# A change to a kernel

A Trainium2 kernel in raw Bass. Each change is traced through the code before it is run; then its result is given, and at the end why.

## The kernel

This version passes the check below. Parts that the changes do not touch are left out, as marked.

~~~python
from contextlib import ExitStack
import concourse.bass as bass
from concourse import mybir
F32 = mybir.dt.float32
ALU = mybir.AluOpType
ACT = mybir.ActivationFunctionType
B, C, L = 16, 192, 3136
CP, CJ = 96, 2
T, NC = 448, 7
EJ = 3
NS = 16
R = 12
CLAMP = 30.0
# ... lines 14 to 18 left out
T1 = T + 1
# ... lines 20 to 27 left out
DECAY, DUBANK, YBANK, WBANK = (0, 2), 4, 5, (6, 7)
class Waits:
    def __init__(self, e):
        self.e, self.at = e, {}
    def wait_ge(self, sem, value):
        if value > self.at.get(sem.num, 0):
            self.e.wait_ge(sem, value)
            self.at[sem.num] = value
def ch(c):
    return slice(c * T, (c + 1) * T)
def rev(ap, s):
    return ap[:, ::-1] if s else ap
def side_schedule():
# ... lines 41 to 51 left out
    def project(i, t, u):
        pe.append((t, "xp", i, 0))
        act.append((t + 0.9, "p1", i, 0))
        sp.append((t + 1.5, "cw", i, 0))
        for e in range(EJ):
            step_size(i, e, t + u[e])
        for G in range(4):
            r = PER * i - NP + 2 * G
            sp.append((max(r + 1, t + 2), "bl", i, G))
            sp.append((max(r + 3, t + 2.1), "cl", i, G))
    def gate(i, e, t):
# ... lines 63 to 106 left out
    for k, (t, name, i, e) in enumerate(plans[0]):
# ... lines 108 to 111 left out
        if t < 0:
            first = dict(used)
    return plans, jobs, first
class Steps:
    def __init__(self, plan):
        self.plan, self.next = plan, 0
    def due(self, g):
        while self.next < len(self.plan) and self.plan[self.next][0] < g + 1:
            self.next += 1
            yield self.plan[self.next - 1][1:]
# ... lines 122 to 124 left out
def build(nc, d, ctx):
    def sb(name, shape, dt=F32):
        return ctx.enter_context(nc.sbuf_tensor(name, shape, dt))
    def sem(name):
# ... lines 129 to 138 stand in the diff
    wout = sb("wout", [128, EJ, C])
    bxz = sb("bxz", [128, 3, EJ])
    xpw = [sb(f"xpw{s}", [128, EJ, 64]) for s in range(2)]
# ... lines 142 to 149 left out
    gs = sb("gs", [CP, 6, CJ])
    st = sb("st", [CP, CJ, NC, 6])
    eps = sb("eps", [128, 1])
    x1 = sb("x1", [CP, CJ, L])
    arena_n = 38656
    arena = sb("arena", [128, arena_n])
    ps = ctx.enter_context(nc.psum_tensor("ps", [128, 8, 512], F32))
    s_ld = [sem(f"x_loaded{c}") for c in range(NC)]
# ... lines 158 to 160 left out
    dd = nc.dram_tensor("taps", (2, 128, EJ, 4, 128), F32, kind="Internal").ap()
    yd = nc.dram_tensor("y_forward", (NC, 128, EJ, T), F32, kind="Internal").ap()
# ... lines 163 to 171 stand in the diff
        loads += [(xpw[s], d[f"xpw{s}"]), (wdt[s], d[f"wdt{s}"]), (Am[s], d[f"alog{s}"]),
                  (vece[s][:, 0:3, :], d[f"vece{s}"]), (tap[:, s, :], d[f"tap{s}"])]
    s_w = sem("weights_loaded")
    s_we = sem("weights_exp")
    s_wv = sem("weights_vec")
    s_wb = sem("weights_bias")
    s_wz, s_wg, s_wd = sem("zero_set"), sem("taps_built"), sem("taps_stored")
    all_w = 16 * len(loads)
    with nc.Block() as blk:
        @blk.sync
        def _(e):
            for dst, src in loads:
                e.dma_start(dst[:], src).then_inc(s_w, 16)
            for c in range(NC):
                e.dma_start(x1[:, :, ch(c)], x_of(d["x"], 0)[:, :, ch(c)]).then_inc(s_ld[c], 16)
# ... lines 187 to 190 left out
                e.dma_start(dd[s], diag[:, :, :, :]).then_inc(s_wd, 16)
                e.wait_ge(s_wd, 16 * (k + 2))
# ... lines 193 to 232 stand in the diff
                for j in range(EJ):
                    for k in range(4):
                        m = e.tensor_scalar(diag[:, j, k, :], ident[:, :], tap[:, s, 4 * j + k:4 * j + k + 1], None,
                                            ALU.mult, ALU.bypass)
                m.then_inc(s_wg, 1)
            for c in range(1, NC):
                e.wait_ge(s_ld[c], 16)
                for j in range(CJ):
                    e.bn_stats(st[:, j, c, :], x1[:, j, ch(c)])
        @blk.tensor
# ... lines 243 to 252 stand in the diff
                        m = e.matmul(ps[:, 1 + i, o:o + 1], wt[:, j, o * 128:(o + 1) * 128], vec1[:, b, j:j + 1],
                                     start=j == 0, stop=j == 1)
                    m.then_inc(s_wb, 1)
    class Norm:
        def __init__(self, ph, banks):
            self.v, self.t, self.a = sem(ph + "_stat_vec"), sem(ph + "_stat_sum"), sem(ph + "_stat_exp")
            self.pm, self.pv = (ps[0:CP, b, 0:CJ] for b in banks)
        def vector(self, e, w, base):
            w.wait_ge(self.t, 1)
            e.tensor_tensor(gs[:, 0, :], mv[:, :, 0], self.pm, ALU.subtract).then_inc(self.v, 1)
            w.wait_ge(self.v, base + 1)
            e.tensor_tensor(gs[:, 1, :], gs[:, 0, :], gs[:, 0, :], ALU.mult).then_inc(self.v, 1)
# ... lines 265 to 276 left out
        def scalar(self, e, w, base):
# ... lines 278 to 280 left out
            e.activation(gs[:, 4, :], gs[:, 3, :], ACT.Exp, scale=-0.5).then_inc(self.a, 1)
    at = [0]
    def take(*shape, parts=128):
        n = 1
        for s in shape:
            n *= s
        o = at[0]
        at[0] += n
        assert at[0] <= arena_n, at[0]
        v = arena[0:parts, o:o + n]
        if len(shape) == 2:
            v = v.rearrange("p (a b) -> p a b", a=shape[0])
# ... lines 293 to 335 stand in the diff
        w.wait_ge(b_ag, 2)
# ... lines 337 to 567 stand in the diff
    xc = take(NXC, T)
    dt = take(NDT, T)
    du = take(NDU, T)
# ... lines 571 to 581 left out
    tmp = gz[0:CP, :, :]
    plans, jobs, first = side_schedule()
# ... lines 584 to 604 left out
    def freed(w, name, i, e=0):
        _, b, k = jobs[name, i, e]
# ... lines 607 to 624 left out
    def layer1_tensor(e):
        w = Waits(e)
        n1.tensor(e, w, 0)
        steps = Steps(plan_pe)
        def job(name, i, k):
            _, b, n = jobs[name, i, k]
            w.wait_ge(c_wf[b], n)
            return ps[:, b, 0:T]
        def side(g):
            for name, i, k in steps.due(g):
                s, c = CHUNK[i]
                if name == "n1":
# ... lines 637 to 649 stand in the diff
                    o = job(name, i, k)
                    for j in range(CJ):
                        m = e.matmul(o, wx[:, j, k * 128:(k + 1) * 128], nrm[:, i % 2, j * T:j * T + T], start=j == 0,
# ... lines 653 to 693 left out
        for g in range(-2, Q + LAG):
# ... lines 695 to 710 left out
            side(g)
        side(Q + 200)
    def layer1_vector(e):
# ... lines 714 to 719 stand in the diff
                if name == "st":
                    w.wait_ge(s_ld[i], 16)
# ... lines 722 to 726 left out
                if name == "nc":
# ... lines 728 to 730 left out
                    e.tensor_tensor(o, o, ps[0:CP, b, 0:T], ALU.subtract).then_inc(c_nc, 1)
# ... lines 732 to 738 left out
                if name == "td":
# ... lines 740 to 742 left out
                    e.tensor_tensor(o, o, ps[:, b, 0:T], ALU.add).then_inc(c_wf[b], 1)
                if name == "ye":
# ... lines 745 to 749 left out
                    e.tensor_tensor(gy[:, k, :], gz[:, k, :], ps[:, YBANK, 0:T], ALU.mult).then_inc(c_yv, 1)
                if name == "ou":
# ... lines 752 to 758 stand in the diff
            w.wait_ge(c_dp, r + 1)
            w.wait_ge(s_bl[p // 2], 16 * (i + 1))
            w.wait_ge(c_sc, q - NB + 1)
            e.tensor_tensor(two(bb[:, q % NB, :]), ps[:, DUBANK, 0:T].unsqueeze(1).to_broadcast([128, 2, T]),
                            br[:, 2 * p:2 * p + 2, :], ALU.mult).then_inc(c_bv, 1)
        def scan(q):
# ... lines 765 to 781 left out
    def layer1_scalar(e):
# ... lines 783 to 785 left out
        steps = Steps(plan_act)
        def side(g):
            for name, i, k in steps.due(g):
                s, c = CHUNK[i]
                r = EJ * i + k
                if name == "ns":
# ... lines 792 to 795 left out
                    for j in range(CJ):
                        e.activation(nrm[:, i % 2, j * T:j * T + T], x1[:, j, ch(c)], ACT.Identity,
                                     scale=gs[:, 4, j:j + 1], bias=gs[:, 5, j:j + 1]).then_inc(c_ns, 1)
# ... lines 799 to 804 left out
                if name == "nr":
                    filled(w, "n2", i)
                    b = bank_of("n2", i)
                    rs = tmp[:, 2, :]
# ... lines 809 to 816 left out
                if name == "xe":
# ... lines 818 to 822 left out
                    e.activation(xh[i % 2][:, k, 3:T + 3], ps[:, b, 0:T], ACT.Identity,
                                 bias=bxz[:, 0, k:k + 1]).then_inc(c_wf[b], 1)
# ... lines 825 to 932 left out
    def layer1_pool(e):
# ... lines 934 to 936 left out
        steps = Steps(plan_pool)
        def side(g):
            for name, i, k in steps.due(g):
                r = EJ * i + k
                if name == "nm":
                    w.wait_ge(c_nr, i + 1)
                    freed(w, "n1", i)
                    for j in range(CJ):
                        o = nrm[:, i % 2, j * T:j * T + T]
                        e.tensor_tensor(o, o, tmp[:, 2, :], ALU.mult).then_inc(c_nm, 1)
                if name == "du":
                    freed(w, "t", i, k)
                    freed(w, "cv", i, k)
                    w.wait_ge(c_dp, r - NDU + 1)
                    w.wait_ge(c_bp, NP * (r - NDU + 1) - NV[NP * max(r - NDU + 1, 0)])
                    e.tensor_tensor(du[:, r % NDU, :], dt[:, r % NDT, :], xc[:, r % NXC, :],
                                    ALU.mult).then_inc(c_du, 1)
                if name == "g":
                    freed(w, "z", i, k)
                    e.tensor_tensor(gz[:, k, :], gz[:, k, :], zs[:, :], ALU.mult).then_inc(c_g, 1)
        def product(q):
            r, i, k, p, s = pair(q)
            w.wait_ge(c_du, r + 1)
            w.wait_ge(s_bl[p // 2], 16 * (i + 1))
            w.wait_ge(c_sc, q - NB + 1)
            e.tensor_tensor(two(bb[:, q % NB, :]), du[:, r % NDU, :].unsqueeze(1).to_broadcast([128, 2, T]),
                            br[:, 2 * p:2 * p + 2, :], ALU.mult).then_inc(c_bp, 1)
# ... lines 964 to 978 left out
    def layer1_sync(e, xnext, xout):
        w = Waits(e)
        for name, i, k in Steps(plan_sp).due(Q + 200):
# ... lines 982 to 1033 left out
            if name == "out":
                freed(w, "o", i, 0)
                freed(w, "o", i, 1)
                e.dma_start(xout[:, :, ch(c)], x1[:, :, ch(c)]).then_inc(s_out, 16)
                w.wait_ge(s_out, 16 * (i - NC + 1))
                e.dma_start(x1[:, :, ch(c)], xnext[:, :, ch(c)]).then_inc(s_ld[c], 16)
        w.wait_ge(s_out, 16 * NC)
        w.wait_ge(s_dg, 32)
    with nc.Fori(0, B) as b:
        xnext, xout = x_of(d["x"][1:B + 1], b), x_of(d["out"], b)
        with nc.Block() as blk:
            @blk.gpsimd
            def _(e):
# ... lines 1047 to 1052 stand in the diff
        with nc.Block() as blk:
            @blk.sync
            def _(e):
# ... lines 1056 to 1060 left out
    with nc.Block() as blk:
        @blk.sync
        def _(e):
            for k in s_ld:
                e.wait_ge(k, 16)
def kernel(**inputs):
# ... lines 1067 to 1070 left out
    l0, l1 = "L0_conv_", "L1_conv_"
    def wt(a, p):
        t = a.T
# ... lines 1074 to 1089 stand in the diff
    }
    for s, sfx in enumerate("fb"):
# ... lines 1092 to 1109 left out
~~~

## The check

Each version is built for the chip and then run in the instruction-level simulator with its race detector on. The run must end, and the outputs must be finite and agree with the reference within bounds. A version can fail by a data race, a semaphore race, a deadlock, NaN or inf, wrong values, a read of memory that it has not written, or a refusal by the build. The simulator fills memory that was never written with NaN and refuses most reads of bytes that still belong to an earlier tile.

## Change 1, to the kernel above

~~~diff
--- before.py
+++ after.py
@@ -129,10 +129,14 @@
         return ctx.enter_context(nc.semaphore(name))
     ident = sb("ident", [128, 128])
     grp = sb("grp", [CP, CP])
-    ones = sb("ones", [CP, CP])
-    cen = sb("cen", [CP, 2, CP])
-    w0 = {m: sb("w0" + m, [CP, CJ, C]) for m in "kvro"}
-    vec0 = sb("vec0", [CP, 8, CJ])
+    ones = sb("ones", [128, 128])
+    w0 = sb("w0", [CP, CJ, 3 * C])
+    wo = [sb(f"wo{k}", [128, C]) for k in range(2)]
+    lnv = sb("lnv", [128, 2, 2])
+    wuv = sb("wuv", [128, 2, 4])
+    outb = sb("outb", [CP, CJ])
+    bout = sb("bout", [CP, CJ])
+    half = sb("half", [128, 1])
     wx = sb("wx", [CP, CJ, 384])
     wz = sb("wz", [CP, CJ, 384])
     vec1 = sb("vec1", [CP, 4, CJ])
@@ -163,9 +167,9 @@
     def x_of(x, b):
         return x[bass.ds(b, 1)].rearrange("o (j p) n -> p (o j) n", p=CP)
     loads = [
-        (ident, d["c_ident"]), (grp, d["c_grp"]), (ones, d["c_ones"]), (cen, d["c_cen"]),
-        (w0["k"], d["wk"]), (w0["v"], d["wv"]), (w0["r"], d["wr"]), (w0["o"], d["wo"]),
-        (vec0[:, 0:4, :], d["vec0"]), (vec0[:, 7:8, :], d["b_out"]),
+        (ident, d["c_ident"]), (grp, d["c_grp"]), (ones, d["c_ones"]),
+        (w0[:, :, 0:C], d["wk"]), (w0[:, :, C:2 * C], d["wv"]), (w0[:, :, 2 * C:3 * C], d["wr"]),
+        (wo[0], d["wo0"]), (wo[1], d["wo1"]), (lnv, d["lnv"]), (wuv[:, :, 0:2], d["wuv"]), (bout, d["b_out"]),
         (wx, d["wx"]), (wz, d["wz"]), (vec1, d["vec1"]), (wout, d["wout"]),
     ]
     for s in range(2):
@@ -193,40 +197,39 @@
         @blk.scalar
         def _(e):
             e.wait_ge(s_w, all_w)
-            e.activation(vec0[:, 4, :], vec0[:, 2, :], ACT.Exp).then_inc(s_we, 1)
+            e.activation(wuv[:, :, 2], wuv[:, :, 0], ACT.Exp).then_inc(s_we, 1)
             for s in range(2):
                 e.activation(Am[s][:, :, :], Am[s][:, :, :], ACT.Exp).then_inc(s_we, 1)
             e.wait_ge(s_wv, 3)
-            e.activation(vec0[:, 5, :], vec0[:, 5, :], ACT.Exp).then_inc(s_we, 1)
+            e.activation(wuv[:, :, 3], wuv[:, :, 3], ACT.Exp).then_inc(s_we, 1)
         @blk.vector
         def _(e):
             e.wait_ge(s_w, all_w)
             e.wait_ge(s_we, 1)
-            e.tensor_scalar(vec0[:, 4, :], vec0[:, 4, :], -1.0, None, ALU.mult, ALU.bypass).then_inc(s_wv, 1)
+            e.tensor_scalar(wuv[:, :, 2], wuv[:, :, 2], -1.0, None, ALU.mult, ALU.bypass).then_inc(s_wv, 1)
             e.wait_ge(s_wv, 1)
-            e.tensor_tensor(vec0[:, 5, :], vec0[:, 4, :], vec0[:, 3, :], ALU.add).then_inc(s_wv, 1)
+            e.tensor_tensor(wuv[:, :, 3], wuv[:, :, 2], wuv[:, :, 1], ALU.add).then_inc(s_wv, 1)
             e.wait_ge(s_wv, 2)
-            e.tensor_scalar(vec0[:, 5, :], vec0[:, 5, :], 40.0, None, ALU.min, ALU.bypass).then_inc(s_wv, 1)
+            e.tensor_scalar(wuv[:, :, 3], wuv[:, :, 3], 40.0, None, ALU.min, ALU.bypass).then_inc(s_wv, 1)
             e.wait_ge(s_we, 4)
-            e.tensor_scalar(vec0[:, 5, :], vec0[:, 5, :], -1.0, None, ALU.add, ALU.bypass)
+            e.tensor_scalar(wuv[:, :, 3], wuv[:, :, 3], -1.0, None, ALU.add, ALU.bypass)
             e.wait_ge(s_wb, 8)
-            e.tensor_copy(vec0[:, 6, :], ps[0:CP, 0, 0:CJ])
+            e.tensor_copy(outb[:, :], ps[0:CP, 0, 0:CJ])
             e.tensor_copy(bxz[:, 0, :], ps[:, 1, 0:EJ])
             e.tensor_copy(bxz[:, 1, :], ps[:, 2, 0:EJ])
             e.tensor_scalar(bxz[:, 2, :], ps[:, 2, 0:EJ], CLAMP, None, ALU.add, ALU.bypass)
             for j in range(CJ):
-                e.tensor_scalar(w0["o"][:, j, :], w0["o"][:, j, :], vec0[:, 0, j:j + 1], None, ALU.mult, ALU.bypass)
+                e.tensor_scalar(wo[j][:, :], wo[j][:, :], lnv[:, 0, j:j + 1], -1.0, ALU.mult, ALU.mult)
                 e.tensor_scalar(wx[:, j, :], wx[:, j, :], vec1[:, 0, j:j + 1], None, ALU.mult, ALU.bypass)
                 e.tensor_scalar(wz[:, j, :], wz[:, j, :], vec1[:, 2, j:j + 1], None, ALU.mult, ALU.bypass)
             e.memset(eps[:, :], 1e-5)
+            e.memset(half[:, :], -0.6931471805599453)
             for s in range(2):
                 e.tensor_scalar(Am[s][:, :, :], Am[s][:, :, :], -1.0, None, ALU.mult, ALU.bypass)
                 e.tensor_scalar(vece[s][:, 3, :], vece[s][:, 0, :], CLAMP, None, ALU.add, ALU.bypass)
                 for j in range(EJ):
                     e.tensor_scalar(skipd[:, s, j, :], ident[:, :], vece[s][:, 2, j:j + 1], None, ALU.mult, ALU.bypass)
             e.memset(zero[:, :, :], 0.0).then_inc(s_wz, 1)
-            for b in DECAY:
-                e.memset(ps[:, b, T:T1], 0.0)
             for s in (1, 0):
                 if not s:
                     e.wait_ge(s_wd, 32)
@@ -243,10 +246,9 @@
         def _(e):
             e.wait_ge(s_w, all_w)
             for o in range(CJ):
-                for j in range(CJ):
-                    m = e.matmul(ps[0:CP, 0, o:o + 1], w0["o"][:, j, o * CP:(o + 1) * CP], vec0[:, 1, j:j + 1],
-                                 start=j == 0, stop=j == 1)
-                m.then_inc(s_wb, 1)
+                e.matmul(ps[0:CP, 0, o:o + 1], wo[0][:, o * CP:(o + 1) * CP], lnv[:, 1, 0:1], start=True, stop=False)
+                e.matmul(ps[0:CP, 0, o:o + 1], wo[1][0:64, o * CP:(o + 1) * CP], lnv[0:64, 1, 1:2], start=False,
+                         stop=True).then_inc(s_wb, 1)
             for i, (wt, b) in enumerate(((wx, 1), (wz, 3))):
                 for o in range(EJ):
                     for j in range(CJ):
@@ -293,43 +295,75 @@
         elif len(shape) == 3:
             v = v.rearrange("p (a b c) -> p a b c", a=shape[0], b=shape[1])
         return v
-    xn = take(CJ, L, parts=CP)
-    kk = take(CJ, L, parts=CP)
-    vv = take(CJ, L, parts=CP)
-    yy = take(CJ, L, parts=CP)
-    Oc = take(3, T + 1, parts=CP)
-    s1 = take(3, T, parts=CP)
-    s2 = take(4, T, parts=CP)
-    bv = take(3, T, parts=CP)
-    pp = take(3, T, parts=CP)
-    qq = take(3, T, parts=CP)
-    rc = take(3, T, parts=CP)
-    tn = take(2, T, parts=CP)
-    sems0 = range(0)
+    NU = 3 * NC
+    MID = NC // 2
+    CLOSE = [(MID, MID)] + [(s, c) for s in range(MID + 1, NC) for c in (s, NC - 1 - s)]
+    GATES = [(0, MID), (2, MID)]
+    for _s in range(MID + 1, NC):
+        GATES += [(0, _s), (0, NC - 1 - _s), (2, _s)]
+    at[0] = 0
+    ys = take(NU, T)
+    sw = take(MID + 1, T)
+    sg = take(len(GATES), T)
+    Ot = take(6, T1)
+    s1 = take(2, T1)
+    bq = take(3, 2 * T1)
+    kk = take(2, T)
+    dn = take(3, 2 * T)
+    rc = take(2, T)
+    tn = take(2, T)
+    sq = take(4, T)
+    ws = take(CJ, 3 * C, parts=CP)
+    bi = take(4)
     n0 = Norm("b", (0, 1))
-    b_xn, b_pj, b_kv, b_rt, b_rr, b_rg = (sem("b_" + k) for k in
-                                         ("xn", "project", "kv", "recept", "relu", "gate"))
-    b_ed, b_o, b_d1, b_d2, b_e1, b_e2 = (sem("b_" + k) for k in ("edge", "max", "da", "db", "ea", "eb"))
-    b_bv, b_q, b_p, b_dn, b_nu, b_ln, b_iv = (sem("b_" + k) for k in
-                                              ("bv", "q", "p", "den", "num", "ln", "inv"))
-    b_nt, b_nw, b_yf, b_yd, b_ya = (sem("b_" + k) for k in ("newt", "newton", "yfwd", "ybwd", "yadd"))
-    b_h, b_ct, b_sq, b_vt, b_rl, b_rs, b_hn, b_ot, b_xo = (sem("b_" + k) for k in
-                                                           ("h", "cent", "sq", "var", "rln", "rsq", "hn", "out", "x"))
-    b_ag = sem("b_aggr")
-    UNIT = [(0, c, j) for c in range(NC) for j in range(CJ)]
-    UNIT += [(1, c, j) for c in reversed(range(NC)) for j in range(CJ)]
-    NU = len(UNIT)
-    HALF = NU // 2
-    PROJECT = [("k", kk, 0), ("v", vv, 0), ("k", kk, 1), ("v", vv, 1)]
-    def ranks(U):
-        return [(U - HALF - 6 - 2 * r, r) for r in range(NC) if 0 <= U - HALF - 6 - 2 * r < 6]
-    ROUNDS = HALF + 6 + 2 * (NC - 1) + 6
-    def kv_done(w, c, j, which):
-        w.wait_ge(b_kv, 4 * c + 2 * j + which + 1)
-    def added(w, c, j):
-        w.wait_ge(b_yf, 2 * c + j + 1)
+    b_ag, b_in, b_ws, b_bm, b_bi = (sem("b_" + k) for k in ("aggr", "init", "scaled", "bias_sum", "bias"))
+    b_k, b_v, b_kv, b_o, b_ed, b_s2, b_s1, b_eb, b_ea = (sem("b_" + k) for k in
+                                                         ("k", "v", "kcopy", "max", "edge", "db", "da", "eb", "ea"))
+    b_bv, b_sc, b_dn, b_ca, b_ln, b_iv, b_tn, b_nw, b_y = (sem("b_" + k) for k in
+                                                           ("bv", "scan", "dennum", "carry", "ln", "inv", "newt",
+                                                            "newton", "y"))
+    b_r, b_r1, b_r2, b_r3, b_rg = (sem("b_" + k) for k in ("recept", "rrelu", "rexp", "rln", "gate"))
+    b_ha, b_h, b_mn, b_hc, b_sq, b_vr, b_rl, b_rs, b_hn, b_op, b_xo = (
+        sem("b_" + k) for k in ("hadd", "h", "mean", "cent", "sq", "var", "rln2", "rsq", "hn", "out", "x"))
+    s_sw = [sem(f"y_swapped{s}") for s in range(MID + 1)]
+    sems0 = [n0.v, n0.t, n0.a, b_ag, b_in, b_ws, b_bm, b_bi, b_k, b_v, b_kv, b_o, b_ed, b_s2, b_s1, b_eb, b_ea, b_bv,
+             b_sc, b_dn, b_ca, b_ln, b_iv, b_tn, b_nw, b_y, b_r, b_r1, b_r2, b_r3, b_rg, b_ha, b_h, b_mn, b_hc, b_sq,
+             b_vr, b_rl, b_rs, b_hn, b_op, b_xo, *s_sw, *s_ld]
+    KB, VB, JB = 4, 5, (6, 7)
+    def atile(u):
+        b = 2 * (u % 2)
+        return ps[:, b:b + 2, :].rearrange("p a b -> p (a b)")[:, 0:2 * T1]
+    def seg(ap):
+        return ap.rearrange("p (a b) -> p a b", a=2)[:, :, 1:T1]
+    def both(ap):
+        return ap.rearrange("p (a b) -> p a b", a=2)
+    def late(n):
+        s, c = CLOSE[n]
+        f = int(c != s)
+        return slice(64 * f, 64 * f + 64), f
+    def plan0():
+        pe, act, dve, pool = [], [], [], []
+        for m in range(len(GATES)):
+            t = 1 + 1.2 * m
+            pe.append((t, "r", m, 0))
+            act += [(t + 0.7, "r1", m, 0), (t + 1.2, "r2", m, 0)]
+        for s in range(MID, NC):
+            pool.append((3 * s + 6.9, "hs", s, 0))
+        for n, (s, c) in enumerate(CLOSE):
+            R = 3 * s + 6 + 0.01 * n
+            pe += [(R + 2.0, "mn", n, 0), (R + 3.0, "vr", n, 0), (R + 3.9, "o", n, 0), (R + 4.4, "o", n, 1)]
+            dve += [(R + 2.5, "hc", n, 0), (R + 3.6, "hn", n, 0), (R + 4.3, "xo", n, 0), (R + 4.7, "xo", n, 1)]
+            act += [(R + 2.8, "sq", n, 0), (R + 3.2, "rs", n, 0)]
+        return [sorted(p, key=lambda a: a[0]) for p in (pe, act, dve, pool)]
+    plan0_pe, plan0_act, plan0_dve, plan0_pool = plan0()
+    ROUNDS = 3 * NC + 12
     def layer0_vector(e):
         w = Waits(e)
+        for k in range(3):
+            e.memset(Ot[:, 2 * k, 0:1], -1e38).then_inc(b_in, 1)
+            e.memset(bq[:, k, 0:T1 + 1:T1], 0.0).then_inc(b_in, 1)
+        for k in range(2):
+            e.memset(s1[:, k, 0:1], -1e38).then_inc(b_in, 1)
         w.wait_ge(s_ld[0], 16)
         for j in range(CJ):
             e.bn_stats(st[:, j, 0, :], x1[:, j, ch(0)]).then_inc(b_ag, 1)
@@ -337,231 +371,264 @@
         for j in range(CJ):
             e.bn_aggr(mv[:, j, :], st[:, j, :, :].rearrange("p a b -> p (a b)")).then_inc(n0.v, 1)
         w.wait_ge(n0.v, n0.vector(e, w, 2))
-        def normalise(c):
-            for j in range(CJ):
-                e.tensor_scalar(xn[:, j, ch(c)], x1[:, j, ch(c)], gs[:, 4, j:j + 1], gs[:, 5, j:j + 1],
-                                ALU.mult, ALU.add).then_inc(b_xn, 1)
-        normalise(0)
-        normalise(1)
+        for i in range(CJ):
+            e.tensor_scalar(ws[:, i, :], w0[:, i, :], gs[:, 4, i:i + 1], None, ALU.mult, ALU.bypass).then_inc(b_ws, 1)
+        w.wait_ge(b_bm, 1)
+        e.tensor_copy(bi[:, 0:2], ps[:, JB[0], 0:2]).then_inc(b_bi, 1)
+        e.tensor_scalar(bi[:, 2:4], ps[:, JB[0], 2:4], CLAMP, None, ALU.add, ALU.bypass).then_inc(b_bi, 1)
+        steps = Steps(plan0_dve)
+        def side(g):
+            for name, n, k in steps.due(g):
+                s, c = CLOSE[n]
+                late_rows, f = late(n)
+                o = ps[:, JB[n % 2], 0:T]
+                ha, hm = ys[:, 3 * c, :], ys[late_rows, 3 * s + 2, :]
+                if name == "hc":
+                    w.wait_ge(b_mn, n + 1)
+                    e.tensor_tensor(ha, ha, o, ALU.subtract).then_inc(b_hc, 1)
+                    e.tensor_tensor(hm, hm, rev(o[late_rows, :], f), ALU.subtract).then_inc(b_hc, 1)
+                if name == "hn":
+                    w.wait_ge(b_rs, n + 1)
+                    e.tensor_tensor(ha, ha, o, ALU.mult).then_inc(b_hn, 1)
+                    e.tensor_tensor(hm, hm, rev(o[late_rows, :], f), ALU.mult).then_inc(b_hn, 1)
+                if name == "xo":
+                    x = x1[:, k, ch(c)]
+                    w.wait_ge(b_op, 2 * n + k + 1)
+                    e.scalar_tensor_tensor(x, o[0:CP, :], outb[:, k:k + 1], x, ALU.add, ALU.add).then_inc(b_xo, 1)
+                    w.wait_ge(b_xo, 2 * n + k + 1)
+                    e.bn_stats(st[:, k, c, :], x).then_inc(b_ag, 1)
         for U in range(ROUNDS):
-            if U % 2 == 0 and U // 2 + 2 < NC:
-                normalise(U // 2 + 2)
             if U < NU:
-                s, c, j = UNIT[U]
-                r = U % 3
-                edge = T if s else 0
-                cur = Oc[:, r, 0:T] if s else Oc[:, r, 1:T + 1]
-                w.wait_ge(b_d2, U - 2)
-                if c == (NC - 1 if s else 0):
-                    e.memset(Oc[:, r, edge:edge + 1], -1e38).then_inc(b_ed, 1)
-                    init = -1e38
-                else:
-                    ro, end = (U - 2) % 3, 0 if s else T
-                    init = Oc[:, ro, end:end + 1]
-                    w.wait_ge(b_o, U - 1)
-                    e.tensor_copy(Oc[:, r, edge:edge + 1], init).then_inc(b_ed, 1)
-                kv_done(w, c, j, 0)
-                w.wait_ge(b_ed, U + 1)
-                e.tensor_tensor_scan(rev(cur, s), vec0[:, 4, j:j + 1].to_broadcast([CP, T]), rev(kk[:, j, ch(c)], s),
-                                     init, ALU.add, ALU.max).then_inc(b_o, 1)
-            u = U - 4
-            if 0 <= u < NU:
-                s, c, j = UNIT[u]
-                t = tn[:, u % 2, :]
-                w.wait_ge(b_nt, u + 1)
-                e.scalar_tensor_tensor(t, t, 2.0, rc[:, u % 3, :], ALU.subtract, ALU.mult).then_inc(b_nw, 1)
-                if s:
-                    w.wait_ge(b_nu, u + 1)
-                    w.wait_ge(b_nw, u + 1)
-                    e.tensor_tensor(t, bv[:, u % 3, :], t, ALU.mult).then_inc(b_yd, 1)
+                s, t = divmod(U, 3)
+                w.wait_ge(b_k, U + 1)
+                w.wait_ge(b_o, U - 2)
+                w.wait_ge(b_s1, U - 5)
+                w.wait_ge(b_ed, U - 5)
+                h = t // 2
+                e.tensor_tensor_scan(Ot[:, 2 * t + s % 2, 1:T1], wuv[:, h, 2:3].to_broadcast([128, T]),
+                                     ps[:, KB, 0:T], Ot[:, 2 * t + 1 - s % 2, T:T1] if s else -1e38, ALU.add,
+                                     ALU.max).then_inc(b_o, 1)
             u = U - 2
             if 0 <= u < NU:
-                s, c, j = UNIT[u]
-                r = u % 3
-                a, b = s1[:, r, :], s2[:, u % 4, :]
-                first = c == (NC - 1 if s else 0)
-                ro, end = (u - 2) % 3, 0 if s else T - 1
-                kv_done(w, c, j, 1)
-                w.wait_ge(b_e2, u + 1)
-                w.wait_ge(b_yf, min(u - 2, HALF))
-                e.tensor_tensor(bv[:, r, :], b, vv[:, j, ch(c)], ALU.mult).then_inc(b_bv, 1)
-                if not first:
-                    w.wait_ge(b_p, u - 1)
-                e.tensor_tensor_scan(rev(qq[:, r, :], s), rev(a, s), rev(b, s),
-                                     0.0 if first else qq[:, ro, end:end + 1], ALU.mult, ALU.add).then_inc(b_q, 1)
+                w.wait_ge(b_sc, u + 1)
+                w.wait_ge(b_y, u - 2)
+                e.scalar_tensor_tensor(both(dn[:, u % 3, :]), seg(bq[:, u % 3, :]), wuv[:, u % 3 // 2, 3:4],
+                                       seg(atile(u)), ALU.mult, ALU.add).then_inc(b_dn, 1)
+            side(U - 0.5)
+            u = U - 1
+            if 0 <= u < NU:
+                w.wait_ge(b_eb, u + 1)
+                w.wait_ge(b_v, u + 1)
+                w.wait_ge(b_bi, 1)
+                e.scalar_tensor_tensor(bq[:, u % 3, T1 + 1:2 * T1], ps[:, VB, 0:T], bi[:, u % 3 // 2:u % 3 // 2 + 1],
+                                       bq[:, u % 3, 1:T1], ALU.add, ALU.mult).then_inc(b_bv, 1)
+            u = U - 3
+            if 0 <= u < NU:
+                t = tn[:, u % 2, :]
+                w.wait_ge(b_tn, u + 1)
+                e.scalar_tensor_tensor(t, t, 2.0, rc[:, u % 2, :], ALU.subtract, ALU.mult).then_inc(b_nw, 1)
+            u = U - 1
+            if 0 <= u < NU:
+                w.wait_ge(b_ea, u + 1)
                 w.wait_ge(b_bv, u + 1)
-                e.tensor_tensor_scan(rev(pp[:, r, :], s), rev(a, s), rev(bv[:, r, :], s),
-                                     0.0 if first else pp[:, ro, end:end + 1], ALU.mult, ALU.add).then_inc(b_p, 1)
-                w.wait_ge(b_q, u + 1)
-                e.scalar_tensor_tensor(b, b, vec0[:, 5, j:j + 1], qq[:, r, :], ALU.mult, ALU.add).then_inc(b_dn, 1)
-                w.wait_ge(b_p, u + 1)
-                e.scalar_tensor_tensor(bv[:, r, :], bv[:, r, :], vec0[:, 5, j:j + 1], pp[:, r, :],
-                                       ALU.mult, ALU.add).then_inc(b_nu, 1)
-            for k, r in ranks(U):
-                c = NC - 1 - r
-                hb = 2 + 2 * (r % 2)
-                if k == 0:
-                    w.wait_ge(b_ya, 2 * r + 2)
-                    w.wait_ge(b_rg, 2 * r + 2)
-                    for j in range(CJ):
-                        h = yy[:, j, ch(c)]
-                        e.scalar_tensor_tensor(h, h, -0.5, xn[:, j, ch(c)], ALU.mult, ALU.mult).then_inc(b_h, 1)
-                if k == 3:
-                    w.wait_ge(b_rs, r + 1)
-                    for o in range(CJ):
-                        e.tensor_tensor(yy[:, o, ch(c)], ps[0:CP, hb + o, 0:T], vv[:, 0, ch(c)],
-                                        ALU.mult).then_inc(b_hn, 1)
-                if k == 5:
-                    for o in range(CJ):
-                        x = x1[:, o, ch(c)]
-                        w.wait_ge(b_ot, 2 * r + o + 1)
-                        e.scalar_tensor_tensor(x, ps[0:CP, hb + o, 0:T], vec0[:, 6, o:o + 1], x,
-                                               ALU.add, ALU.add).then_inc(b_xo, 1)
-                        w.wait_ge(b_xo, 2 * r + o + 1)
-                        e.bn_stats(st[:, o, c, :], x).then_inc(b_ag, 1)
+                w.wait_ge(b_ca, u - 2)
+                w.wait_ge(b_in, 8)
+                e.tensor_tensor_scan(atile(u), atile(u), bq[:, u % 3, :], 0.0, ALU.mult, ALU.add).then_inc(b_sc, 1)
+            side(U)
         w.wait_ge(b_ag, 2 + 2 * NC)
         for j in range(CJ):
             e.bn_aggr(mv[:, j, :], st[:, j, :, :].rearrange("p a b -> p (a b)"))
     def layer0_tensor(e):
         w = Waits(e)
         n0.tensor(e, w, 2)
-        def product(out, name, j, c):
+        def product(b, m, s, t):
+            f, r = x1[:, :, ch(s)], x1[:, :, ch(NC - 1 - s)]
+            o = C * m
             for i in range(CJ):
-                m = e.matmul(out, w0[name][:, i, j * CP:(j + 1) * CP], xn[:, i, ch(c)], start=i == 0, stop=i == 1)
-            return m
-        def project(c, parts):
-            w.wait_ge(b_xn, 2 * c + 2)
-            for p in parts:
-                name, _, j = PROJECT[p]
-                w.wait_ge(b_kv, 4 * (c - 1) + p + 1)
-                product(ps[0:CP, p, 0:T], name, j, c).then_inc(b_pj, 1)
-        w.wait_ge(n0.v, 7)
-        project(0, range(4))
+                last = dict(start=i == 0, stop=i == 1)
+                if t == 0:
+                    k = e.matmul(ps[:, b, 0:T], ws[:, i, o:o + 128], f[:, i, :], **last)
+                if t == 1:
+                    k = e.matmul(ps[:, b, 0:T], ws[:, i, o:o + 128], rev(r[:, i, :], 1), **last)
+                if t == 2:
+                    e.matmul(ps[0:64, b, 0:T], ws[:, i, o + 128:o + C], f[:, i, :], **last)
+                    k = e.matmul(ps[64:128, b, 0:T], ws[:, i, o + 128:o + C], rev(r[:, i, :], 1), **last)
+            return k
+        def keys(u):
+            w.wait_ge(b_o, u)
+            w.wait_ge(b_kv, u)
+            product(KB, 0, *divmod(u, 3)).then_inc(b_k, 1)
+        steps = Steps(plan0_pe)
+        def side(g):
+            for name, n, k in steps.due(g):
+                if name == "r":
+                    t, s = GATES[n]
+                    w.wait_ge(b_bi, 2)
+                    w.wait_ge(b_rg, n - 1)
+                    product(JB[n % 2], 2, s, t).then_inc(b_r, 1)
+                    continue
+                s, c = CLOSE[n]
+                rows, f = late(n)
+                o = ps[:, JB[n % 2], 0:T]
+                ha, hm = ys[:, 3 * c, :], rev(ys[rows, 3 * s + 2, :], f)
+                if name == "mn":
+                    w.wait_ge(b_rg, len(GATES))
+                    w.wait_ge(b_h, 3 * (s - MID) + 3)
+                    w.wait_ge(b_xo, 2 * (n - 1))
+                    w.wait_ge(b_ag, 2 + 2 * (n - 1))
+                    e.matmul(o, ones[:, :], ha, start=True, stop=False)
+                    e.matmul(o, ones[rows, :], hm, start=False, stop=True).then_inc(b_mn, 1)
+                if name == "vr":
+                    w.wait_ge(b_sq, 2 * n + 2)
+                    e.matmul(o, ones[:, :], sq[:, 2 * (n % 2), :], start=True, stop=False)
+                    e.matmul(o, ones[rows, :], rev(sq[rows, 2 * (n % 2) + 1, :], f), start=False,
+                             stop=True).then_inc(b_vr, 1)
+                if name == "o":
+                    w.wait_ge(b_hn, 2 * n + 2)
+                    w.wait_ge(b_xo, 2 * n + k)
+                    e.matmul(o[0:CP, :], wo[0][:, k * CP:(k + 1) * CP], ha, start=True, stop=False)
+                    e.matmul(o[0:CP, :], wo[1][rows, k * CP:(k + 1) * CP], hm, start=False, stop=True).then_inc(b_op, 1)
+        w.wait_ge(b_ws, 2)
+        keys(0)
+        for m in (1, 2):
+            for k in range(2):
+                o = ps[:, JB[0], 2 * (m - 1) + k:2 * (m - 1) + k + 1]
+                for i in range(CJ):
+                    g = gs[:, 5, i:i + 1]
+                    if not k:
+                        a = e.matmul(o, w0[:, i, C * m:C * m + 128], g, start=i == 0, stop=i == 1)
+                    else:
+                        e.matmul(o[0:64, :], w0[:, i, C * m + 128:C * m + C], g, start=i == 0, stop=i == 1)
+                        a = e.matmul(o[64:128, :], w0[:, i, C * m + 128:C * m + C], g, start=i == 0, stop=i == 1)
+        a.then_inc(b_bm, 1)
         for U in range(ROUNDS):
-            if U // 2 + 1 < NC:
-                project(U // 2 + 1, (0, 1) if U % 2 == 0 else (2, 3))
-            if HALF <= U < NU and U % 2 == 0:
-                r = (U - HALF) // 2
-                w.wait_ge(b_kv, 4 * NC)
-                w.wait_ge(b_rr, 2 * r)
-                for j in range(CJ):
-                    product(ps[0:CP, j, 0:T], "r", j, NC - 1 - r).then_inc(b_rt, 1)
-            for k, r in ranks(U):
-                c = NC - 1 - r
-                hb = 2 + 2 * (r % 2)
-                if k == 0:
-                    w.wait_ge(b_h, 2 * r + 2)
-                    w.wait_ge(b_xo, 2 * (r - 1))
-                    for o in range(CJ):
-                        for j in range(CJ):
-                            m = e.matmul(ps[0:CP, hb + o, 0:T], cen[:, int(j != o), :], yy[:, j, ch(c)],
-                                         start=j == 0, stop=j == 1)
-                        m.then_inc(b_ct, 1)
-                if k == 2:
-                    w.wait_ge(b_sq, 2 * r + 2)
-                    w.wait_ge(b_rl, r - 1)
-                    for j in range(CJ):
-                        m = e.matmul(ps[0:CP, 6 + r % 2, 0:T], ones[:, :], xn[:, j, ch(c)], start=j == 0, stop=j == 1)
-                    m.then_inc(b_vt, 1)
-                if k == 4:
-                    w.wait_ge(b_hn, 2 * r + 2)
-                    for o in range(CJ):
-                        for j in range(CJ):
-                            m = e.matmul(ps[0:CP, hb + o, 0:T], w0["o"][:, j, o * CP:(o + 1) * CP], yy[:, j, ch(c)],
-                                         start=j == 0, stop=j == 1)
-                        m.then_inc(b_ot, 1)
+            if U + 1 < NU:
+                keys(U + 1)
+            side(U - 0.5)
+            if U < NU:
+                w.wait_ge(b_bv, U)
+                product(VB, 1, *divmod(U, 3)).then_inc(b_v, 1)
+            side(U)
     def layer0_scalar(e):
         e.preload_act_table_set("natural_log_exp_and_others")
         w = Waits(e)
         n0.scalar(e, w, 2)
-        def project(c, parts):
-            for p in parts:
-                _, dst, j = PROJECT[p]
-                w.wait_ge(b_pj, 4 * c + p + 1)
-                e.activation(dst[:, j, ch(c)], ps[0:CP, p, 0:T], ACT.Copy).then_inc(b_kv, 1)
-        project(0, range(4))
+        def copy(u):
+            w.wait_ge(b_k, u + 1)
+            w.wait_ge(b_s2, u - 1)
+            e.activation(kk[:, u % 2, :], ps[:, KB, 0:T], ACT.Copy).then_inc(b_kv, 1)
+        steps = Steps(plan0_act)
+        def side(g):
+            for name, n, _ in steps.due(g):
+                o = ps[:, JB[n % 2], 0:T]
+                if name == "r1":
+                    w.wait_ge(b_r, n + 1)
+                    e.activation(o, o, ACT.Relu, bias=bi[:, 2 + GATES[n][0] // 2:3 + GATES[n][0] // 2]).then_inc(b_r1, 1)
+                    w.wait_ge(b_r1, n + 1)
+                    e.activation(o, o, ACT.Exp, scale=-1.0, bias=CLAMP).then_inc(b_r2, 1)
+                if name == "r2":
+                    w.wait_ge(b_r2, n + 1)
+                    e.activation(o, o, ACT.Ln, bias=1.0).then_inc(b_r3, 1)
+                    w.wait_ge(b_r3, n + 1)
+                    e.activation(sg[:, n, :], o, ACT.Exp, scale=-1.0, bias=half[:, :]).then_inc(b_rg, 1)
+                if name in ("sq", "rs"):
+                    s, c = CLOSE[n]
+                    rows, f = late(n)
+                if name == "sq":
+                    w.wait_ge(b_hc, 2 * n + 2)
+                    w.wait_ge(b_vr, n - 1)
+                    e.activation(sq[:, 2 * (n % 2), :], ys[:, 3 * c, :], ACT.Square).then_inc(b_sq, 1)
+                    e.activation(sq[rows, 2 * (n % 2) + 1, :], ys[rows, 3 * s + 2, :], ACT.Square).then_inc(b_sq, 1)
+                if name == "rs":
+                    w.wait_ge(b_vr, n + 1)
+                    e.activation(o, o, ACT.Ln, bias=eps[:, :]).then_inc(b_rl, 1)
+                    w.wait_ge(b_rl, n + 1)
+                    e.activation(o, o, ACT.Exp, scale=-0.5).then_inc(b_rs, 1)
+        copy(0)
+        for U in range(ROUNDS):
+            if U + 1 < NU:
+                copy(U + 1)
+            u = U - 2
+            if 0 <= u < NU:
+                w.wait_ge(b_dn, u + 1)
+                w.wait_ge(b_nw, u - 1)
+                e.activation(rc[:, u % 2, :], dn[:, u % 3, 0:T], ACT.Ln).then_inc(b_ln, 1)
+                w.wait_ge(b_ln, u + 1)
+                e.activation(rc[:, u % 2, :], rc[:, u % 2, :], ACT.Exp, scale=-1.0).then_inc(b_iv, 1)
+            side(U - 0.5)
+            if U < NU:
+                s, t = divmod(U, 3)
+                if U + 3 < NU:
+                    w.wait_ge(b_o, U + 1)
+                    w.wait_ge(b_s1, U - 2)
+                    e.activation(Ot[:, 2 * t + 1 - s % 2, 0:1], Ot[:, 2 * t + s % 2, T:T1], ACT.Copy).then_inc(b_ed, 1)
+                w.wait_ge(b_s2, U + 1)
+                b = bq[:, t, 1:T1]
+                e.activation(b, b, ACT.Exp).then_inc(b_eb, 1)
+                w.wait_ge(b_s1, U + 1)
+                w.wait_ge(b_dn, U - 1)
+                w.wait_ge(b_ca, U - 1)
+                e.activation(both(atile(U)), s1[:, U % 2, :].unsqueeze(1).to_broadcast([128, 2, T1]), ACT.Exp,
+                             bias=wuv[:, t // 2, 2:3]).then_inc(b_ea, 1)
+            u = U - 1
+            if 0 <= u < NU - 3:
+                w.wait_ge(b_sc, u + 1)
+                e.activation(bq[:, u % 3, 0:T1 + 1:T1], atile(u)[:, T:2 * T1:T1], ACT.Copy).then_inc(b_ca, 1)
+            side(U)
+    def layer0_pool(e):
+        w = Waits(e)
+        steps = Steps(plan0_pool)
+        def side(g):
+            for _, s, _ in steps.due(g):
+                c = NC - 1 - s
+                a, m, g = ys[:, 3 * s, :], ys[:, 3 * s + 2, :], 3 * (s - MID)
+                w.wait_ge(b_y, 3 * s + 3)
+                w.wait_ge(s_sw[c], 32)
+                w.wait_ge(b_rg, 2 + 3 * (s - MID))
+                e.tensor_tensor(a, a, rev(ys[:, 3 * c + 1, :], 1), ALU.add).then_inc(b_ha, 1)
+                e.tensor_tensor(m, m, rev(sw[:, c, :], 1), ALU.add).then_inc(b_ha, 1)
+                if s == MID:
+                    n = 0
+                    w.wait_ge(b_ha, 2)
+                    e.tensor_tensor(a, a, sg[:, 0, :], ALU.mult).then_inc(b_h, 1)
+                    e.tensor_tensor(m, m, sg[:, 1, :], ALU.mult).then_inc(b_h, 2)
+                    continue
+                b = ys[:, 3 * c, :]
+                e.tensor_tensor(b, b, rev(ys[:, 3 * s + 1, :], 1), ALU.add).then_inc(b_ha, 1)
+                n = 2 + 3 * (s - MID - 1)
+                w.wait_ge(b_ha, 2 + 3 * (s - MID))
+                e.tensor_tensor(a, a, sg[:, n, :], ALU.mult).then_inc(b_h, 1)
+                e.tensor_tensor(m, m, sg[:, n + 2, :], ALU.mult).then_inc(b_h, 1)
+                e.tensor_tensor(b, b, sg[:, n + 1, :], ALU.mult).then_inc(b_h, 1)
         for U in range(ROUNDS):
             if U < NU:
-                j = UNIT[U][2]
-                a, b = s1[:, U % 3, :], s2[:, U % 4, :]
-                w.wait_ge(b_d1, U + 1)
-                e.activation(a, a, ACT.Exp, bias=vec0[:, 4, j:j + 1]).then_inc(b_e1, 1)
-                w.wait_ge(b_d2, U + 1)
-                e.activation(b, b, ACT.Exp).then_inc(b_e2, 1)
+                s, t = divmod(U, 3)
+                w.wait_ge(b_o, U + 1)
+                w.wait_ge(b_kv, U + 1)
+                w.wait_ge(b_dn, U - 2)
+                e.tensor_tensor(bq[:, t, 1:T1], kk[:, U % 2, :], Ot[:, 2 * t + s % 2, 1:T1],
+                                ALU.subtract).then_inc(b_s2, 1)
+                w.wait_ge(b_ed, U - 2)
+                w.wait_ge(b_in, 8)
+                w.wait_ge(b_ea, U - 1)
+                e.tensor_tensor(s1[:, U % 2, 1:T1], Ot[:, 2 * t + s % 2, 0:T], Ot[:, 2 * t + s % 2, 1:T1],
+                                ALU.subtract).then_inc(b_s1, 1)
+            u = U - 4
+            if 0 <= u < NU:
+                w.wait_ge(b_nw, u + 1)
+                e.tensor_tensor(ys[:, u, :], dn[:, u % 3, T:2 * T], tn[:, u % 2, :], ALU.mult).then_inc(b_y, 1)
             u = U - 2
             if 0 <= u < NU:
-                q = rc[:, u % 3, :]
-                w.wait_ge(b_dn, u + 1)
-                w.wait_ge(b_nw, u - 2)
-                e.activation(q, s2[:, u % 4, :], ACT.Ln).then_inc(b_ln, 1)
-                w.wait_ge(b_ln, u + 1)
-                e.activation(q, q, ACT.Exp, scale=-1.0).then_inc(b_iv, 1)
-            if U // 2 + 1 < NC:
-                project(U // 2 + 1, (0, 1) if U % 2 == 0 else (2, 3))
-            if HALF <= U < NU and U % 2 == 0:
-                r = (U - HALF) // 2
-                c = NC - 1 - r
-                w.wait_ge(b_rt, 2 * r + 2)
-                for j in range(CJ):
-                    o = xn[:, j, ch(c)]
-                    k = 3 * (2 * r + j)
-                    e.activation(o, ps[0:CP, j, 0:T], ACT.Relu, bias=CLAMP).then_inc(b_rr, 1)
-                    w.wait_ge(b_rr, 2 * r + j + 1)
-                    e.activation(o, o, ACT.Exp, scale=-1.0, bias=CLAMP).then_inc(b_rc, 1)
-                    w.wait_ge(b_rc, 2 * (2 * r + j) + 1)
-                    e.activation(o, o, ACT.Ln, bias=1.0).then_inc(b_rc, 1)
-                    w.wait_ge(b_rc, 2 * (2 * r + j) + 2)
-                    e.activation(o, o, ACT.Exp, scale=-1.0).then_inc(b_rg, 1)
-            for k, r in ranks(U):
-                c = NC - 1 - r
-                hb = 2 + 2 * (r % 2)
-                if k == 1:
-                    for o in range(CJ):
-                        w.wait_ge(b_ct, 2 * r + 2)
-                        e.activation(xn[:, o, ch(c)], ps[0:CP, hb + o, 0:T], ACT.Square).then_inc(b_sq, 1)
-                if k == 2:
-                    rs = vv[:, 0, ch(c)]
-                    w.wait_ge(b_vt, r + 1)
-                    e.activation(rs, ps[0:CP, 6 + r % 2, 0:T], ACT.Ln, bias=eps[0:CP, :]).then_inc(b_rl, 1)
-                    w.wait_ge(b_rl, r + 1)
-                    e.activation(rs, rs, ACT.Exp, scale=-0.5).then_inc(b_rs, 1)
-    def layer0_pool(e):
-        w = Waits(e)
-        for U in range(ROUNDS):
-            if U < NU:
-                s, c, j = UNIT[U]
-                r = U % 3
-                cur = Oc[:, r, 0:T] if s else Oc[:, r, 1:T + 1]
-                prv = Oc[:, r, 1:T + 1] if s else Oc[:, r, 0:T]
-                w.wait_ge(b_o, U + 1)
-                w.wait_ge(b_p, U - 2)
-                e.tensor_tensor(s1[:, r, :], prv, cur, ALU.subtract).then_inc(b_d1, 1)
-                w.wait_ge(b_iv, U - 3)
-                w.wait_ge(b_nt, U - 3)
-                e.tensor_tensor(s2[:, U % 4, :], kk[:, j, ch(c)], cur, ALU.subtract).then_inc(b_d2, 1)
-            u = U - 4
-            if 0 <= u < HALF:
-                s, c, j = UNIT[u]
-                w.wait_ge(b_nw, u + 1)
-                w.wait_ge(b_nu, u + 1)
-                e.tensor_tensor(yy[:, j, ch(c)], bv[:, u % 3, :], tn[:, u % 2, :], ALU.mult).then_inc(b_yf, 1)
-            u = U - 3
-            if 0 <= u < NU:
                 w.wait_ge(b_iv, u + 1)
-                w.wait_ge(b_yf, min(u - 1, HALF))
-                w.wait_ge(b_ya, u - 1 - HALF)
-                e.tensor_tensor(tn[:, u % 2, :], s2[:, u % 4, :], rc[:, u % 3, :], ALU.mult).then_inc(b_nt, 1)
-            u = U - 4
-            if HALF <= u < NU:
-                s, c, j = UNIT[u]
-                ya = yy[:, j, ch(c)]
-                w.wait_ge(b_yd, u - HALF + 1)
-                added(w, c, j)
-                e.tensor_tensor(ya, ya, tn[:, u % 2, :], ALU.add).then_inc(b_ya, 1)
-    b_rc = sem("b_rchain")
-    sems0 = [n0.v, n0.t, n0.a, b_xn, b_pj, b_kv, b_rt, b_rr, b_rg, b_rc, b_ed, b_o, b_d1, b_d2, b_e1, b_e2, b_bv, b_q,
-             b_p, b_dn, b_nu, b_ln, b_iv, b_nt, b_nw, b_yf, b_yd, b_ya, b_h, b_ct, b_sq, b_vt, b_rl, b_rs, b_hn,
-             b_ot, b_xo, b_ag, *s_ld]
+                w.wait_ge(b_y, u - 1)
+                e.tensor_tensor(tn[:, u % 2, :], dn[:, u % 3, 0:T], rc[:, u % 2, :], ALU.mult).then_inc(b_tn, 1)
+            side(U)
+    def layer0_sync(e):
+        for s in range(MID + 1):
+            e.wait_ge(b_y, 3 * s + 3)
+            for f in range(2):
+                e.dma_start(sw[64 - 64 * f:128 - 64 * f, s, :],
+                            ys[64 * f:64 * f + 64, 3 * s + 2, :]).then_inc(s_sw[s], 16)
     at[0] = 0
     nrm = take(2, CJ * T, parts=CP)
     xh = [take(EJ, T + 3) for _ in range(2)]
@@ -637,13 +704,13 @@
                     w.wait_ge(c_ns, 2 * i + 2)
                     o = job(name, i, k)
                     for j in range(CJ):
-                        m = e.matmul(o[0:CP, :], ones[:, :], nrm[:, i % 2, j * T:j * T + T], start=j == 0, stop=j == 1)
+                        m = e.matmul(o[0:CP, :], ones[0:CP, 0:CP], nrm[:, i % 2, j * T:j * T + T], start=j == 0, stop=j == 1)
                     m.then_inc(c_wt, 1)
                 if name == "n2":
                     w.wait_ge(c_nq, 2 * i + 2)
                     o = job(name, i, k)
                     for j in range(CJ):
-                        m = e.matmul(o[0:CP, :], ones[:, :], tmp[:, j, :], start=j == 0, stop=j == 1)
+                        m = e.matmul(o[0:CP, :], ones[0:CP, 0:CP], tmp[:, j, :], start=j == 0, stop=j == 1)
                     m.then_inc(c_wt, 1)
                 if name == "x":
                     w.wait_ge(c_nm, 2 * i + 2)
@@ -714,6 +781,8 @@
         w = Waits(e)
         w.wait_ge(n1.v, n1.vector(e, w, 0))
         e.memset(xh[0][:, :, 0:3], 0.0).then_inc(c_pad, 1)
+        for b in DECAY:
+            e.memset(ps[:, b, T:T1], 0.0)
         steps = Steps(plan_dve)
         def side(g):
             for name, i, k in steps.due(g):
@@ -752,7 +821,7 @@
                     filled(w, "o", i, k)
                     b = bank_of("o", i, k)
                     x = x1[:, k, ch(c)]
-                    e.scalar_tensor_tensor(x, ps[0:CP, b, 0:T], vec0[:, 7, k:k + 1], x, ALU.add,
+                    e.scalar_tensor_tensor(x, ps[0:CP, b, 0:T], bout[:, k:k + 1], x, ALU.add,
                                            ALU.add).then_inc(c_wf[b], 1)
         def product(q):
             r, i, k, p, s = pair(q)
@@ -1047,6 +1116,7 @@
                 for q in sems1:
                     e.sem_clear(range(q.num, q.num + 1))
                 layer0_pool(e)
+            blk.sync(layer0_sync)
             blk.scalar(layer0_scalar)
             blk.vector(layer0_vector)
             blk.tensor(layer0_tensor)
@@ -1074,16 +1144,20 @@
         return np.ascontiguousarray(t.reshape(t.shape[0] // p, p, t.shape[1]).transpose(1, 0, 2))
     def cols(names, p):
         return np.ascontiguousarray(np.stack([v[n].reshape(-1, p).T for n in names], axis=1))
+    def tiles(names):
+        return np.ascontiguousarray(np.stack(
+            [np.stack([v[n][0:128], np.concatenate([v[n][128:]] * 2)], axis=1) for n in names], axis=1))
     arrays = {
         "x": np.concatenate([v["x"].reshape(B, C, L), np.zeros((1, C, L), v["x"].dtype)]),
         "c_ident": np.eye(128, dtype=np.float32),
         "c_grp": np.kron(np.eye(CP // 6), np.ones((6, 6)) / 6).astype(np.float32),
-        "c_ones": np.full((CP, CP), 1.0 / C, np.float32),
-        "c_cen": np.stack([np.eye(CP) - 1.0 / C, np.full((CP, CP), -1.0 / C)], axis=1).astype(np.float32),
+        "c_ones": np.full((128, 128), 1.0 / C, np.float32),
         "wk": wt(v[l0 + "Wk"], CP), "wv": wt(v[l0 + "Wv"], CP),
-        "wr": wt(v[l0 + "Wr"], CP), "wo": wt(v[l0 + "Wo"], CP),
-        "vec0": cols([l0 + "ln_g", l0 + "ln_b", l0 + "w_decay", l0 + "u"], CP),
-        "b_out": cols([l1 + "b_out"], CP),
+        "wr": wt(v[l0 + "Wr"], CP), "wo0": np.ascontiguousarray(v[l0 + "Wo"].T[0:128]),
+        "wo1": np.ascontiguousarray(np.concatenate([v[l0 + "Wo"].T[128:]] * 2)),
+        "lnv": tiles([l0 + "ln_g", l0 + "ln_b"]),
+        "wuv": np.ascontiguousarray(tiles([l0 + "w_decay", l0 + "u"]).transpose(0, 2, 1)),
+        "b_out": np.ascontiguousarray(v[l1 + "b_out"].reshape(CJ, CP).T),
         "wx": wt(v[l1 + "W_in_x"], CP), "wz": wt(v[l1 + "W_in_z"], CP),
         "vec1": cols([l1 + "g1", l1 + "b1", l1 + "g2", l1 + "b2"], CP),
         "wout": wt(v[l1 + "W_out"], 128),
~~~

### Trace

1. The hunks in order.
- Buffers: `cen`, `vec0` and the `w0` dict go. `w0` [96,2,576], `wo` x2, `lnv`, `wuv`, `outb`, `bout`, `half` arrive, and `ones` grows to 128x128.
- Loads: the list follows the new buffers.
- Setup: the exp/min chain moves to `wuv`, `wo` is scaled by -ln_g, and the DECAY memset leaves.
- Setup tensor: `outb` matmuls, K=128 then K=64.
- Layer 0: new arena tiles, semaphores, `plan0`, and all four engine streams. PSUM banks are 0-3 (`atile`), 4 (`KB`), 5 (`VB`), 6/7 (`JB`).
- `layer0_sync`: half-swaps into `sw`, counted on `s_sw`.
- Layer 1: `ones[0:CP, 0:CP]`, the DECAY memset, `bout`.
- Host: `tiles`, new arrays.

2. Arena space: 9408 + 1792 + 11*448 + 2694 + 898 + 2694 + 896 + 2688 + 896 + 896 + 1792 + 1152 + 4 = 30738, under 38656. `GATES` has 2 + 3*3 = 11 entries, so `sg` fits. Outside the arena, `w0` plus `wo` take the same 6144 bytes per partition as the old dict, and `cen` frees more than the small tiles add.

3. Setup counts. `s_we` reaches 1, 3, then 4 after `s_wv` 3, and `e.wait_ge(s_we, 4)` matches. `s_wb` gets 2 from the `outb` loop and 6 from `wx`/`wz`, which meets 8. `wuv[:, :, 0:2]` is filled by DMA and columns 2 and 3 are written before being read. `tiles` gives [128, name, half], and the transpose gives [128, half, name], matching both tiles. Dimensions of the raw `ln_g` arrays are not set in the printed lines.

4. Is the sign right? `tn` becomes (t - 2)*rc, a negative reciprocal, so `ys` is negative; `wo` carries -1 and LayerNorm keeps the sign. The halving comes from `half` = -ln 2 in the last gate Exp. The absent key bias cancels between numerator and denominator. Values agree so far.

5. Scan with carry: `s1[:, k, 0:1]` is -1e38, so the Exp gives 0 at slot 449 and the second half restarts from the carry in `bq`. For u=0, `bq` slots 0 and 449 were zeroed and counted in `b_in` (3*2 + 2 = 8), for which the scan waits. `atile(u)[:, T:2*T1:T1]` names 448 and 897, the two final states. This closes.

6. Main pipeline at a middle round, U=10. PE `keys(11)` needs `b_o` 11, from the vector scan of round 10, and `b_kv` 11, from ACT `copy(10)` of round 9. ACT `copy(11)` needs `b_s2` 10, from Pool round 9. Vector dn(8) needs `b_sc` 9 (round 9) and `b_y` 6 (Pool round 9). Vector sc(9) needs `b_ea` 10 (ACT round 9). ACT ca(9) needs `b_sc` 10 from vector round 10. No cycle among these.

7. Do two engines meet in one PSUM bank? ACT's copy and the vector max scan both read `ps[:, KB, 0:T]` after the same `b_k`, unordered. ACT ca(u) and vector dn(u) likewise both read `atile(u)`. The Trainium skill's PSUM page counts read against read in one bank and quadrant as a collision. No bytes are changed by either, so whether the race detector reports such a pair is not shown. A possible fault, kept open.

8. Swap and pool. `sw[:, c]` waits 32 = two DMAs of 16. For s=3, `b_h` gets 1 + 2 = 3, and `mn` for n=0 waits 3*(0)+3 = 3. For s=4, `b_ha` reaches 2 + 3 = 5, the value waited for, and gates 2, 3, 4 are covered by `b_rg` 5. Good.

9. Now the closing steps. `CLOSE` = (3,3), (4,4), (4,2), (5,5), (5,1), (6,6), (6,0). The times use `R = 3 * s + 6 + 0.01 * n`:
- n=0: R=15.00, so o at 18.90 and 19.40, xo at 19.30 and 19.70.
- n=1: R=18.01, so o(1,0) at 21.91, o(1,1) at 22.41; xo(1,0) at 22.31, xo(1,1) at 22.71.
- n=2: R=18.02, so o(2,0) at 21.92, o(2,1) at 22.42; xo(2,0) at 22.32, xo(2,1) at 22.72.
Sorting gives PE the order o(1,0), o(2,0), o(1,1), o(2,1), and vector xo(1,0), xo(2,0), xo(1,1), xo(2,1).

10. Does n=0 alone work? o(0,0) waits `b_xo` 0 and raises `b_op` to 1; xo(0,0) waits `b_op` 1 and raises `b_xo` to 1; o(0,1) waits `b_xo` 1; xo(0,1) waits 2. Both counters stand at 2. The bank is shared by the k=0 and k=1 products, so this alternation is what the wait protects.

11. Does the interleaved pair satisfy the same counts? The PE wait is `w.wait_ge(b_xo, 2*n + k)`.
- o(1,0): waits `b_xo` 2, met; `b_op` becomes 3.
- xo(1,0): `b_op` >= 2*1+0+1 = 3, met; `b_xo` becomes 3.
- o(2,0): waits `b_xo` 4. Only 3 increments exist.
- The next vector item, xo(2,0), waits `b_op` 2*2+0+1 = 5, while `b_op` is 3.
- xo(1,1), which would be the fourth increment in the intended numbering, stands behind xo(2,0) and also needs `b_op` 4, from o(1,1), which stands behind o(2,0) on PE.
`Waits` does not skip it: the highest `b_xo` value PE has waited for is 2. `b_xo` is raised by no other line. PE waits for vector and vector waits for PE, for ever.

12. Could an earlier wait let the order change? Earlier steps of the pair are met: the two mn at 20.01/20.02 need `b_h` 6 and `b_xo` 2; hc, sq, vr, rs and hn all use counts that follow the same n order (`b_hc` 2n+2, `b_vr` n+1, `b_rs` n+1). PE draws both o(1,0) and o(2,0) in `side(21)`, as both times are below 22. Both streams are strict sequences of waits, so no timing avoids it.

13. Remaining places: layer 1's DECAY memset follows the barrier between blocks and precedes the scans on the same engine; the ACT decay writes there use lines left out. `ones[0:CP, 0:CP]` holds 1/192 as before.

14. Weighing: the read-read bank pairs are possible findings that depend on the detector's rule. The `b_xo` / `b_op` cycle at n=1 and n=2 is certain on every schedule of the first batch iteration. The expected first failure is a hang with PE at o(2,0) and vector at xo(2,0).

Verdict before the run: it deadlocks (chance of passing: 3 in 100).

### Result

The version failed with a data race.

~~~text
PsumBankConflict: PSUM bank conflict (core 0): DVE READ(ps) and the earlier Activation READ(ps) both use PSUM bank 4, partitions 0-31, and nothing orders them: the earlier instruction is Activation instruction #7 and engine DVE is only synchronized with Activation instructions through #6.
Prior Instruction I-595 : ACT Activation wait:S[b_k]>=1 out=[dt.float32@arena_set+22414:[[38656, 128], [1, 448]]] in=[dt.float32@ps_set+2048:[[4096, 128], [1, 448]], 0, 1, 0] func=ActivationFunctionType.Copy  update:S[b_kcopy]++1
Current Instruction I-1084 : DVE TensorScalarPtr wait:S[b_k]>=1 out=[dt.float32@arena_set+16129:[[38656, 128], [1, 448]]] in=[dt.float32@wuv_set+2:[[8, 128], [0, 448]], -100000000000000000000000000000000000000, dt.float32@ps_set+2048:[[4096, 128], [1, 448]]] op0=AluOpType.add reverse0=False op1=AluOpType.max reverse1=False apply_transpose=False is_tensor_scalar_addr=False is_scalar_tensor_tensor=True is_tensor_tensor_scan=True negate_second_output=False  update:S[b_max]++1
  Fil
~~~

## Trying a fix

Step 7 found it: Activation's I-595 (`copy(0)`, #7) and DVE's I-1084 (`scan`) both wait only `b_k` 1 on bank 4; DVE is synchronized through #6. Order both; likewise its `atile` pair, `ca`/`dn`. Steps 9 to 11's `b_xo`/`b_op` cycle needs n-major plan times.

~~~diff
--- before.py
+++ after.py
@@ -352,6 +352,6 @@
         for n, (s, c) in enumerate(CLOSE):
             R = 3 * s + 6 + 0.01 * n
-            pe += [(R + 2.0, "mn", n, 0), (R + 3.0, "vr", n, 0), (R + 3.9, "o", n, 0), (R + 4.4, "o", n, 1)]
-            dve += [(R + 2.5, "hc", n, 0), (R + 3.6, "hn", n, 0), (R + 4.3, "xo", n, 0), (R + 4.7, "xo", n, 1)]
+            pe += [(R + 2.0, "mn", n, 0), (R + 3.0, "vr", n, 0), (R + 3.9, "o", n, 0), (R + 3.905, "o", n, 1)]
+            dve += [(R + 2.5, "hc", n, 0), (R + 3.6, "hn", n, 0), (R + 4.3, "xo", n, 0), (R + 4.305, "xo", n, 1)]
             act += [(R + 2.8, "sq", n, 0), (R + 3.2, "rs", n, 0)]
         return [sorted(p, key=lambda a: a[0]) for p in (pe, act, dve, pool)]
@@ -402,4 +402,5 @@
                 s, t = divmod(U, 3)
                 w.wait_ge(b_k, U + 1)
+                w.wait_ge(b_kv, U + 1)
                 w.wait_ge(b_o, U - 2)
                 w.wait_ge(b_s1, U - 5)
@@ -412,4 +413,5 @@
             if 0 <= u < NU:
                 w.wait_ge(b_sc, u + 1)
+                w.wait_ge(b_ca, min(u + 1, NU - 3))
                 w.wait_ge(b_y, u - 2)
                 e.scalar_tensor_tensor(both(dn[:, u % 3, :]), seg(bq[:, u % 3, :]), wuv[:, u % 3 // 2, 3:4],
~~~

`scan(U)` now follows `copy(U)` of ACT's previous round; `dn(u)` follows `ca(u)`, capped at the 18 carries. The plans run both columns of one n before the next, and `keys` for the vector's next round precedes the waiting PE steps, so no new cycle appears. The remaining risk is a fault in banks the left-out layer 1 lines use, chiefly around the moved DECAY memset, or wrong values that the race hid. A pass is more likely than not. Chance of passing: 66 in 100.

The patched version deadlocked.

~~~text
DeadlockException: Deadlock detected!
simulate(): machine quiescent with 42 timeline(s) still parked — deadlock:
  core 0 I-1000: parked on DeviceAcquire { device: Engine { engine: Activation, component: WAIT_STAGE }, role: OTHER, parts: DeviceParts { mask: 65535, mode: 0 } }
  core 0 I-1001: parked on DeviceAcquire { device: Engine { engine: Activation, component: WAIT_STAGE }, role: OTHER, parts: DeviceParts { mask: 65535, mode: 0 } }
  core 0 I-1003: parked on DeviceAcquire { device: Engine { engine: Activation, component: WAIT_STAGE }, role: OTHER, parts: DeviceParts { mask: 65535, mode: 0 } }
  core 0 I-1004: parked on DeviceAcquire { device: Engine { engine: Activation, component: WAIT_STAGE }, role: OTHER, parts: DeviceParts { mask: 65535, mode: 0 } }
[cut]
~~~

### A second try, on top of the first

The bank report is gone and the run stops later, so the first patch held up to a fault that the race had hidden. The message, cut as shown, names I-1000 to I-1004 parked behind the Activation wait stage and prints no semaphore. Counted from I-595, `copy(0)`, Activation's stream reaches `ea` of round 20 at about I-998. Its wait is `w.wait_ge(b_ca, U - 1)`, so 19 at U=20, but `ca` runs only under `0 <= u < NU - 3`, for u 0 to 17: `b_ca` ends at 18. The change's uncapped wait sets it off. A repair can cap the count at `NU - 3`; `b_dn` 19 still guards `atile(18)`. A further `ca` would only serve the count. The other printed counts stay reachable: `b_ed` 18, `b_ha` 11, `b_h` 12, `b_xo` 14.

~~~diff
--- before.py
+++ after.py
@@ -570,5 +570,5 @@
                 w.wait_ge(b_s1, U + 1)
                 w.wait_ge(b_dn, U - 1)
-                w.wait_ge(b_ca, U - 1)
+                w.wait_ge(b_ca, min(U - 1, NU - 3))
                 e.activation(both(atile(U)), s1[:, U % 2, :].unsqueeze(1).to_broadcast([128, 2, T1]), ACT.Exp,
                              bias=wuv[:, t // 2, 2:3]).then_inc(b_ea, 1)
~~~

With the cap, `ea(20)` waits for 18, which `ca(17)` supplies; `ca(18)` does not exist, and `dn(18)`, the last reader of that tile, is already counted by `b_dn` 19. The closing steps of n=1 to 6 then run for the first time, with every count recounted and both plans in the same n order. Left are an unseen bank overlap in layer 1 around the moved DECAY memset and wrong values, neither of which has been reached so far. Chance of passing: 72 in 100.

The patched version passed the check.

The last run differs from the deadlocked one by the cap alone, so it bears the cap out, although the deadlock message names no semaphore. The three hunks of the first patch were not tested apart, and the patched version was not run on a chip. The patch cures the races and the hangs. Only the `copy` and `scan` pair was reported; the `ca` and `dn` pair and the `b_xo`/`b_op` cycle are read from the code. The first try named only left-out lines and hidden wrong values as the remaining risk, but the next fault stood in a printed line. It gives up two read overlaps, `copy` with `scan` and `ca` with `dn`. "The closing steps of n=1 to 6 then run for the first time" is false: `mn` and `hc` of n=1 and 2 do not depend on `ea(20)`. "I-1000 to I-1004" overstates the printed list, which lacks I-1002.

## Why change 1 failed

The deciding rule is in the Trainium skill's PSUM page: two engines may not access one bank and quadrant at once, reads included. Before the change the scan read `kk` from SBUF and ACT alone read the projections from PSUM. The page measured wrong read data and status 1004 when such reads overlap, so on a chip an overlap of these reads could give wrong values.

The second fault follows from counting: a wait for at least a count that no remaining increment can reach never ends.

The trace in hindsight. Step 7 found the reported pair, then left it open because "No bytes are changed by either". That is not the test: reads that meet in a bank count as a collision. Step 14 then ranked the pair as merely possible and named the hang at o(2,0) as the expected first failure, which is false. The pair comes at U=0.

Even without the race, that hang would not come first. Step 6 checked the waits at U=10 only, and no step recounted the main pipeline's waits in its last rounds, where ACT's `w.wait_ge(b_ca, U - 1)` asks for 19 at U=20 and `0 <= u < NU - 3` allows 18 carries. ACT stops there, before `sq` of n=1, so PE stops at the vr step of n=1 and never reaches its o steps. Step 12's "Earlier steps of the pair are met" and step 14's "certain on every schedule" are therefore false.

The order and the counts of steps 9 to 11 recount correctly, and the cycle would hang once the o steps of n=1 were reached. No run met it: the race came first, and the first try had already changed the plan times.

To carry over. When a change lets two engines access one PSUM bank in the same quadrant, reads included, look for something that orders the two accesses; without it, treat the pair as a fault on trn2 and rank it by the round in which it first occurs. Then compare each wait's count in the last rounds with the total that its guarded increments reach.
